# A change to a kernel

A Trainium2 kernel in raw Bass. Each change is traced through the code before it is run; then its result is given, and at the end why.

## The inputs

From the reference program:

~~~python
kernel_name = 'mk_early_fusion_d2_tok_img256_r4_02622d'
~~~

The reference program's inputs, by name, type and shape:

~~~text
x: float32 [8, 3, 64, 64]
txt: float32 [8, 77, 64]
L0_tok_ln1_g: float32 [192]
L0_tok_ln1_b: float32 [192]
L0_tok_W1: float32 [192, 64]
L0_tok_b1: float32 [64]
L0_tok_ln2_g: float32 [64]
L0_tok_ln2_b: float32 [64]
L0_tok_Wp1: float32 [64, 64]
L0_tok_bp1: float32 [64]
L0_tok_lnp_g: float32 [64]
L0_tok_lnp_b: float32 [64]
L0_tok_Wp2: float32 [64, 64]
L0_tok_bp2: float32 [64]
L0_attn_ln_g: float32 [64]
L0_attn_ln_b: float32 [64]
L0_attn_w_qkv: float32 [64, 768]
L0_attn_w_out: float32 [256, 64]
L0_attn_b_out: float32 [64]
L0_attn_res_kernel: float32 [8, 1, 33, 1]
L0_ffn_Wr: float32 [64, 8]
L0_ffn_br: float32 [8]
L0_ffn_ln_g: float32 [8, 64]
L0_ffn_ln_b: float32 [8, 64]
L0_ffn_W1: float32 [8, 64, 256]
L0_ffn_b1: float32 [8, 256]
L0_ffn_W2: float32 [8, 256, 64]
L0_ffn_b2: float32 [8, 64]
L1_attn_e: float32 [4, 512, 64]
L1_attn_p: float32 [512, 64]
L1_attn_ln_scale: float32 [64]
L1_attn_W_q: float32 [8, 64, 64]
L1_attn_W_k: float32 [8, 64, 64]
L1_attn_W_v: float32 [8, 64, 64]
L1_attn_W_o: float32 [64, 512]
L1_attn_gamma: float32 [1, 8, 1, 1]
L1_ffn_sW1: float32 [64, 64]
L1_ffn_sb1: float32 [64]
L1_ffn_sW2: float32 [64, 128]
L1_ffn_sb2: float32 [128]
L1_ffn_sW3: float32 [128, 64]
L1_ffn_sb3: float32 [64]
L1_ffn_eW1: float32 [4, 64, 128]
L1_ffn_eb1: float32 [4, 128]
L1_ffn_eW2: float32 [4, 128, 64]
L1_ffn_eb2: float32 [4, 64]
L1_ffn_eW3: float32 [4, 64, 64]
L1_ffn_eb3: float32 [4, 64]
L1_ffn_gW: float32 [64, 4]
L1_ffn_gb: float32 [4]
~~~

## The kernel

This version passes the check below. Parts that the changes do not touch are left out, as marked.

~~~python
from contextlib import ExitStack
import numpy as np
import concourse.bass as bass
from concourse import mybir
F32 = mybir.dt.float32
F32R = mybir.dt.float32r
ALU = mybir.AluOpType
ACT = mybir.ActivationFunctionType
AX = mybir.AxisListType
B = 8
D = 64
NI = 64
# ... lines 13 to 19 left out
NL = LM - ZL + 1
# ... lines 21 to 25 left out
DH = 32
# ... lines 27 to 33 left out
SW = NL + DH
ITERS = 6
# ... lines 36 to 85 left out
LOOP2 = ["f_x", "f_xw", "f_as", "f_pq", "f_pk", "f_v", "f_s3", "f_s1", "f_t3", "f_w", "f_t1", "f_q", "f_ka", "f_kd",
         "f_vu", "f_m3", "f_nm3", "f_mm1", "f_sub1", "f_e3", "f_e1", "f_p3", "f_z3", "f_r3", "f_w0", "f_z1", "f_e10",
         "f_p1", "f_pt", "f_m0", "f_y0", "f_m1", "f_m2", "f_sa", "f_n", "f_td", "f_st", "f_u", "f_o", "f_oo", "f_out",
# ... lines 89 to 92 left out
def program(nc, xpatch, txt, w1, ln1, vec, mat, wide, const, out):
    with ExitStack() as ctx:
# ... lines 95 to 102 left out
            done = [sems.pop(name) for name in list(sems) if name != "loaded"]
            nc.clear_and_free_semaphores(done)
            nc.all_engine_barrier()
        PS = ctx.enter_context(nc.psum_tensor("PS", [128, 8, 512], F32))
# ... lines 107 to 135 left out
        s_load = sem("loaded")
# ... lines 137 to 146 left out
        def atb(name, i, o, n, k):
            return i * (2 * n) + (o * n + k + 1 + FREE.get(name, 0))
# ... lines 149 to 156 left out
        def need(eng, *waits):
            for name, value in waits:
                eng.wait_ge(sem(name), value)
            eng.wait_ge(s_load, 16)
# ... lines 161 to 265 left out
        S = ExitStack()
# ... lines 267 to 469 left out
        S = ExitStack()
# ... lines 471 to 475 left out
        AS = ts("AS", [KP, 2, H, SW])
# ... lines 477 to 485 left out
        ST = ts("ST", [KP, H, SW])
        SA = ts("SA", [NL, H, SW])
        NN = ts("NN", [KP, H, SW])
        TD = ts("TD", [NL, H, SW])
# ... lines 490 to 606 left out
        HALVES = 2 * ITERS
        TAPS_AT = (0, 3, 2, 2, 1, 1, 1, 1, 0, 4, 0, 2)
        assert sum(TAPS_AT) == HALO + 1
        heads4 = lambda x: x.rearrange("p (g n) -> p g n", g=4)
        SMALL = slice(NL, SW)
        with nc.Block() as block:
            @block.sync
            def _(sp):
                started(sp, LOOP2)
                sp.sem_inc(sem("f_started"), 1)
            @block.tensor
            def _(pe):
                def front(i, o, k):
                    a = o % 2
                    if k == 0:
                        need(pe, ("f_x", atb("f_x", i, o, 1, 1)), ("f_pt", atb("f_pt", i, o, 3, 0)))
                        for j in range(4):
                            last = nc.tensor.matmul(PS[:, j // 2, (j % 2) * UL:(j % 2 + 1) * UL],
                                                    MA[0:KP, W_QKV + j * 128:W_QKV + (j + 1) * 128],
                                                    XS[:, :], start=True, stop=True)
                            if j % 2:
                                last.then_inc(sem("f_pk" if j == 3 else "f_pq"), 1)
                    elif k == 1:
                        need(pe, ("f_x", atb("f_x", i, o, 1, 1)))
                        for t in range(2):
                            last = nc.tensor.matmul(PS[0:UT, 2, t * 256:(t + 1) * 256], XS[:, t * UT:(t + 1) * UT],
                                                    MA[0:KP, W_QKV + 512:W_QKV + 768], start=True, stop=True)
                        last.then_inc(sem("f_v"), 1)
                    elif k in (2, 3):
                        for u in (2 * k - 4, 2 * k - 3):
                            if u == 0:
                                need(pe, ("f_q", atb("f_q", i, o, 1, 1)), ("f_ka", atb("f_ka", i, o, 1, 1)),
                                     ("f_kd", atb("f_kd", i, o, 1, 1)))
                            elif u == 2:
                                need(pe, ("f_vu", atb("f_vu", i, o, 1, 1)))
                            elif u == 3:
                                need(pe, ("f_e3", atb("f_e3", i, o, 4, 1)))
                            nc.tensor.matmul(PS[0:KP, u % 3, 0:2 * U].rearrange("p (g n) -> p g n", g=2),
                                             QM[:, u // 2, U:UL], KM[:, u // 2, u % 2 * 2:u % 2 * 2 + 2, 0:U],
                                             start=True, stop=True).then_inc(sem("f_s3"), 1)
                    elif k in (4, 5):
                        for u in (2 * k - 8, 2 * k - 7):
                            if u < 3:
                                need(pe, ("f_e3", atb("f_e3", i, o, 4, u + 2)))
                            else:
                                need(pe, ("f_sub1", atb("f_sub1", i, o, 4, 1)))
                            nc.tensor.matmul(PS[0:UT, (u + 1) % 3, 0:4 * KP].rearrange("p (g n) -> p g n", g=4),
                                             QM[:, u // 2, u % 2 * UT:(u % 2 + 1) * UT], KM[:, u // 2, :, U:UL],
                                             start=True, stop=True).then_inc(sem("f_s1"), 1)
                    elif k in (6, 7):
                        for u in (2 * k - 12, 2 * k - 11):
                            if u < 3:
                                need(pe, ("f_sub1", atb("f_sub1", i, o, 4, u + 2)))
                            else:
                                need(pe, ("f_p3", atb("f_p3", i, o, 4, 1)))
                            for g in range(2):
                                for t in range(2):
                                    c = (2 * g + t) * KP
                                    last = nc.tensor.transpose(PS[0:UT, (u + 2) % 3, c:c + KP],
                                                               E3[:, 2 * u + g, t * UT:(t + 1) * UT], ident[0:KP, 0:KP])
                            last.then_inc(sem("f_t3"), 1)
                    elif k == 8:
                        need(pe, ("f_p3", atb("f_p3", i, o, 4, 4)))
                        for h in range(H):
                            for t in range(2):
                                last = nc.tensor.matmul(PS[0:NL, 0, h * DH:(h + 1) * DH], P3[:, h, t, 0:NL],
                                                        VU[:, t, h * DH:(h + 1) * DH], start=t == 0, stop=t == 1)
                        last.then_inc(sem("f_w"), 1)
                    elif k in (10, 11):
                        for u in ((0, 1) if k == 10 else (2,)):
                            if u == 0:
                                need(pe, ("f_p1", atb("f_p1", i, o, 1, 1)))
                            elif u == 2:
                                need(pe, ("f_w0", atb("f_w0", i, o, 1, 1)))
                            for h in range(3 * u, min(3 * u + 3, H)):
                                for t in range(2):
                                    c = h % 3 * U + t * UT
                                    last = nc.tensor.transpose(PS[0:NL, (u + 1) % 3, c:c + KP], P1[:, 2 * h + t, :],
                                                               ident[0:KP, 0:KP])
                            last.then_inc(sem("f_t1"), 1)
                def taps(j0, j1):
                    for j in range(j0, j1):
                        c = j % 2 * D
                        nc.tensor.matmul(PS[c:c + D, 3, 0:NP], TAP[:, j, :], XW[:, 2 * j:2 * j + NP],
                                         start=j < 2, stop=j == HALO - 1, skip_group_check=True)
                def start(i, o):
                    a = o % 2
                    need(pe, ("f_as", atb("f_as", i, o, 1, 1)), ("f_w0", atb("f_w0", i, o, 1, 1)))
                    for q in range(2):
                        for h in range(4 * q, 4 * q + 4):
                            last = nc.tensor.matmul(PS[0:NL, 4 + q, (h % 4) * SW:(h % 4 + 1) * SW],
                                                    AS[:, a, h, 0:NL], AS[:, a, h, :], start=True, stop=True)
                        last.then_inc(sem("f_m0"), 1)
                def body(i, o, ahead):
                    j = 0
                    for it in range(ITERS):
                        for n in range(2):
                            for q in range(2):
                                c0 = NL if n and it == ITERS - 1 else 0
                                if n:
                                    need(pe, ("f_n", atb("f_n", i, o, HALVES, 2 * it + q + 1)))
                                elif it:
                                    need(pe, ("f_st", atb("f_st", i, o, HALVES, 2 * it - 1 + q)))
                                else:
# ... lines 711 to 717 stand in the diff
                            if ahead:
                                front(i, o + 1, k)
                            if TAPS_AT[k]:
                                if j == 0:
                                    need(pe, ("f_xw", atb("f_xw", i, o, 1, 1)), ("f_res", atb("f_res", i, o, 1, 0)))
                                taps(j, j + TAPS_AT[k])
                                j += TAPS_AT[k]
                    if ahead:
                        start(i, o + 1)
                    need(pe, ("f_u", atb("f_u", i, o, 1, 1)), ("f_pt", atb("f_pt", i, o, 3, 3)))
                    for h in range(H):
                        r, hh = h % 4, h // 4
                        last = nc.tensor.matmul(PS[32 * r:32 * r + 32, 6, hh * U:(hh + 1) * U], UU[:, h, :], PT[:, o, h, :],
                                                start=True, stop=True)
                    last.then_inc(sem("f_o"), 1)
                    need(pe, ("f_oo", atb("f_oo", i, o, 1, 1)))
                    for t in range(2):
                        wo = WI[:, X_WO + t * D:X_WO + (t + 1) * D]
                        nc.tensor.matmul(PS[0:D, 3, 0:COPIES * NI], wo,
                                         OO[:, t, 0:NI].unsqueeze(1).broadcast_to([128, COPIES, NI]),
                                         start=False, stop=False, skip_group_check=True)
                        last = nc.tensor.matmul(PS[0:D, 3, COPIES * NI:N], wo, OO[:, t, NI:NI + NX],
                                                start=False, stop=t == 1, skip_group_check=True)
                    last.then_inc(sem("f_out"), 1)
                pe.wait_ge(sem("f_started"), 1)
                for k in range(HALVES):
                    front(0, 0, k)
                start(0, 0)
                batches(pe, body)
            @block.scalar
            def _(act):
                def front(i, o, k):
                    a = o % 2
                    if k == 0:
                        need(act, ("f_pq", atb("f_pq", i, o, 1, 1)))
                        nc.scalar.copy(QM[:, :, :], PS[:, 0, 0:2 * UL].rearrange("p (j n) -> p j n", j=2)
                                       ).then_inc(sem("f_q"), 1)
                        need(act, ("f_pk", atb("f_pk", i, o, 1, 1)))
                        for r in (2, 3):
                            rows = slice(32 * r, 32 * r + 32)
                            last = nc.scalar.copy(KM[rows, :, r, :], PS[rows, 1, 0:2 * UL].rearrange("p (j n) -> p j n", j=2))
                        last.then_inc(sem("f_ka"), 1)
                    elif k in (2, 3):
                        for u in (2 * k - 4, 2 * k - 3):
                            need(act, ("f_nm3", atb("f_nm3", i, o, 4, u + 1)))
                            for g in range(2):
                                h = 2 * u + g
                                last = nc.scalar.activation(E3[0:NL, h, :], PS[0:NL, u % 3, g * U:(g + 1) * U], ACT.Exp,
                                                            scale=SC, bias=M3[:, h:h + 1], accum_out=Z3[:, 1, h:h + 1])
                            last.then_inc(sem("f_e3"), 1)
                    elif k in (6, 7):
                        if k == 6:
                            need(act, ("f_sub1", atb("f_sub1", i, o, 4, 4)))
                            nc.scalar.activation(E1_[:, :, :, :], E1_[:, :, :, :], ACT.Exp, scale=SC).then_inc(sem("f_e1"), 1)
                        for u in (2 * k - 12, 2 * k - 11):
                            need(act, ("f_t3", atb("f_t3", i, o, 4, u + 1)))
                            nc.scalar.copy(P3[0:UT, 2 * u:2 * u + 2, :, :].rearrange("p g t n -> p (g t n)"),
                                           PS[0:UT, (u + 2) % 3, 0:4 * KP]).then_inc(sem("f_p3"), 1)
                    elif k in (10, 11):
                        for u in ((0, 1) if k == 10 else (2,)):
                            need(act, ("f_t1", atb("f_t1", i, o, 3, u + 1)))
                            n = min(3, H - 3 * u)
                            nc.scalar.copy(PT[0:NL, a, 3 * u:3 * u + n, :].rearrange("p g n -> p (g n)"),
                                           PS[0:NL, (u + 1) % 3, 0:n * U]).then_inc(sem("f_pt"), 1)
                def body(i, o, ahead):
                    for q in range(2):
                        need(act, ("f_m0", atb("f_m0", i, o, 2, q + 1)))
                        both = heads4(PS[0:NL, 4 + q, 0:4 * SW])
                        nc.scalar.mul(ST[0:NL, 4 * q:4 * q + 4, 0:NL], both[:, :, 0:NL], RCK[:, 0:1])
                        nc.scalar.copy(ST[0:NL, 4 * q:4 * q + 4, SMALL], both[:, :, SMALL]).then_inc(sem("f_y0"), 1)
                    for it in range(ITERS):
                        c0 = NL if it == ITERS - 1 else 0
                        for q in range(2):
                            if it:
                                need(act, ("f_st", atb("f_st", i, o, HALVES, 2 * it - 1 + q)))
                            else:
                                need(act, ("f_y0", atb("f_y0", i, o, 2, q + 1)))
                            nc.scalar.mul(SA[:, 4 * q:4 * q + 4, c0:SW], ST[0:NL, 4 * q:4 * q + 4, c0:SW], S_D
                                          ).then_inc(sem("f_sa"), 1)
                        if ahead:
                            front(i, o + 1, 2 * it)
                            front(i, o + 1, 2 * it + 1)
                    need(act, ("f_st", atb("f_st", i, o, HALVES, HALVES)))
# ... lines 801 to 804 left out
                for k in range(HALVES):
# ... lines 806 to 808 left out
            def _(pool):
# ... lines 810 to 822 left out
                def body(i, o, ahead):
# ... lines 824 to 828 left out
                    for it in range(ITERS):
                        c0 = NL if it == ITERS - 1 else 0
                        for q in range(2):
                            need(pool, ("f_sa", atb("f_sa", i, o, HALVES, 2 * it + q + 1)),
                                 ("f_n", atb("f_n", i, o, HALVES, 2 * it + q + 1)))
                            nc.gpsimd.tensor_tensor(TD[:, 4 * q:4 * q + 4, c0:SW], SA[:, 4 * q:4 * q + 4, c0:SW],
                                                    NN[0:NL, 4 * q:4 * q + 4, c0:SW], ALU.subtract).then_inc(sem("f_td"), 1)
                        if ahead and it:
                            front(i, o + 1, 2 * it)
                pool.wait_ge(sem("f_started"), 1)
                for k in (0, 4, 8):
                    front(0, 0, k)
                batches(pool, body)
            @block.vector
            def _(dve):
                v = nc.vector
                def front(i, o, k):
                    a = o % 2
                    if k == 0:
                        need(dve, ("f_pk", atb("f_pk", i, o, 1, 1)))
                        for r in (0, 1):
                            rows = slice(32 * r, 32 * r + 32)
                            last = v.tensor_copy(KM[rows, :, r, :], PS[rows, 1, 0:2 * UL].rearrange("p (j n) -> p j n", j=2))
                        last.then_inc(sem("f_kd"), 1)
                    elif k == 1:
                        need(dve, ("f_v", atb("f_v", i, o, 1, 1)))
                        v.tensor_tensor(VU[0:UT, :, :], PS[0:UT, 2, :].rearrange("p (t n) -> p t n", t=2),
                                        CO[0:UT, C_KW:C_KW + 2].unsqueeze(2).broadcast_to([UT, 2, H * DH]),
                                        ALU.mult).then_inc(sem("f_vu"), 1)
                    elif k in (2, 3):
                        for u in (2 * k - 4, 2 * k - 3):
                            s3 = PS[0:NL, u % 3, 0:2 * U].rearrange("p (g n) -> p g n", g=2)
                            top = M3[:, 2 * u:2 * u + 2]
                            need(dve, ("f_s3", atb("f_s3", i, o, 4, u + 1)))
                            v.tensor_reduce(top, s3, AX.X, ALU.max).then_inc(sem("f_m3"), 1)
                            need(dve, ("f_m3", atb("f_m3", i, o, 4, u + 1)))
                            v.tensor_scalar(top, top, -SC, None, ALU.mult).then_inc(sem("f_nm3"), 1)
                    elif k in (4, 5):
                        for u in (2 * k - 8, 2 * k - 7):
                            s1 = PS[0:UT, (u + 1) % 3, 0:4 * KP].rearrange("p (g n) -> p g n", g=4)[:, :, 0:NL]
                            need(dve, ("f_s1", atb("f_s1", i, o, 4, u + 1)))
                            v.tensor_reduce(M1[:, u, :], s1, AX.X, ALU.max).then_inc(sem("f_mm1"), 1)
                            need(dve, ("f_mm1", atb("f_mm1", i, o, 4, u + 1)))
                            v.tensor_tensor(E1_[:, u // 2 * 4:u // 2 * 4 + 4, u % 2, :], s1,
                                            M1[:, u, :].unsqueeze(2).broadcast_to([UT, 4, NL]),
                                            ALU.subtract).then_inc(sem("f_sub1"), 1)
                    elif k == 6:
                        e1 = E1_[:, :, :, :].rearrange("p h t n -> p (h t) n")
                        need(dve, ("f_e1", atb("f_e1", i, o, 1, 1)))
                        v.tensor_reduce(Z1[:, 0, :], e1, AX.X, ALU.add).then_inc(sem("f_z1"), 1)
                        need(dve, ("f_z1", atb("f_z1", i, o, 3, 1)))
                        v.scalar_tensor_tensor(out=Z1[:, 1, :], in0=e1[:, :, 0], scalar=float(ZL - 1), in1=Z1[:, 0, :],
                                               op0=ALU.mult, op1=ALU.add).then_inc(sem("f_z1"), 1)
                    elif k == 7:
                        e1 = E1_[:, :, :, :].rearrange("p h t n -> p (h t) n")
                        need(dve, ("f_z1", atb("f_z1", i, o, 3, 2)))
                        v.reciprocal(Z1[:, 2, :], Z1[:, 1, :]).then_inc(sem("f_z1"), 1)
                        v.tensor_scalar(e1[:, :, 0], e1[:, :, 0], ROOT, None, ALU.mult).then_inc(sem("f_e10"), 1)
                        need(dve, ("f_e3", atb("f_e3", i, o, 4, 4)))
                        v.tensor_reduce(Z3[:, 0, :], E3[0:NL, :, 0:NI], AX.X, ALU.add).then_inc(sem("f_z3"), 1)
                    elif k == 8:
                        need(dve, ("f_z3", atb("f_z3", i, o, 4, 1)))
                        v.scalar_tensor_tensor(out=Z3[:, 2, :], in0=Z3[:, 0, :], scalar=float(COPIES - 1), in1=Z3[:, 1, :],
                                               op0=ALU.mult, op1=ALU.add).then_inc(sem("f_z3"), 1)
                        need(dve, ("f_z3", atb("f_z3", i, o, 4, 2)))
                        v.scalar_tensor_tensor(out=Z3[:, 3, :], in0=E3[0:NL, :, U - 1], scalar=float(PAD - 1), in1=Z3[:, 2, :],
                                               op0=ALU.mult, op1=ALU.add).then_inc(sem("f_z3"), 1)
                    elif k == 9:
                        need(dve, ("f_z3", atb("f_z3", i, o, 4, 3)))
                        v.reciprocal(Z3[:, 0, :], Z3[:, 3, :]).then_inc(sem("f_z3"), 1)
                        need(dve, ("f_z3", atb("f_z3", i, o, 4, 4)))
                        v.tensor_scalar(Z3[:, 2, :], Z3[:, 0, :], CO[0:NL, C_DV:C_DV + 1], None, ALU.mult
                                        ).then_inc(sem("f_r3"), 1)
                        need(dve, ("f_w", atb("f_w", i, o, 1, 1)), ("f_r3", atb("f_r3", i, o, 1, 1)))
                        v.tensor_tensor(AS[0:NL, a, :, SMALL], PS[0:NL, 0, 0:H * DH].rearrange("p (g n) -> p g n", g=H),
                                        Z3[:, 2, :].unsqueeze(2).broadcast_to([NL, H, DH]), ALU.mult).then_inc(sem("f_w0"), 1)
                def body(i, o, ahead):
                    for it in range(ITERS):
                        c0 = NL if it == ITERS - 1 else 0
                        for q in range(2):
                            need(dve, ("f_m1", atb("f_m1", i, o, HALVES, 2 * it + q + 1)))
                            v.scalar_tensor_tensor(out=NN[0:NL, 4 * q:4 * q + 4, :], in0=ST[0:NL, 4 * q:4 * q + 4, :],
                                                   scalar=N_S, in1=heads4(PS[0:NL, 4 + q, 0:4 * SW]),
                                                   op0=ALU.mult, op1=ALU.add).then_inc(sem("f_n"), 1)
                        if ahead:
                            front(i, o + 1, 2 * it)
                        for q in range(2):
                            need(dve, ("f_m2", atb("f_m2", i, o, HALVES, 2 * it + q + 1)),
# ... lines 917 to 923 stand in the diff
                            front(i, o + 1, 2 * it + 1)
                    b = bass.ds(i * 2 + o, 1)
                    flat = lambda x: x.rearrange("p a n -> p (a n)")
                    need(dve, ("f_out", atb("f_out", i, o, 1, 1)))
                    v.tensor_tensor(flat(HT[0:D, b, 0:COPIES * NI]).rearrange("p (r n) -> p r n", r=COPIES),
                                    PS[0:D, 3, 0:COPIES * NI].rearrange("p (r n) -> p r n", r=COPIES),
                                    flat(HX[:, b, 0:NI]).unsqueeze(1).broadcast_to([D, COPIES, NI]), ALU.add
                                    ).then_inc(sem("f_hx"), 1)
                    v.tensor_tensor(flat(HT[0:D, b, COPIES * NI:N]), PS[0:D, 3, COPIES * NI:N], flat(HX[:, b, NI:NI + NX]),
                                    ALU.add).then_inc(sem("f_hx"), 1)
                    need(dve, ("f_hx", atb("f_hx", i, o, 2, 2)))
                    v.tensor_tensor(flat(HT[0:D, b, 0:N]), PS[D:128, 3, 0:N], flat(HT[0:D, b, 0:N]), ALU.add
                                    ).then_inc(sem("f_res"), 1)
                dve.wait_ge(sem("f_started"), 1)
                for k in range(HALVES):
                    front(0, 0, k)
                batches(dve, body)
        phase_over()
        S.close()
        first.close()
        XM = sb("XM", [128, B + 1, NP], F32R)
        XR = sb("XR", [D, B, NP])
        XN = sb("XN", [D, B, NP])
        WR = sb("WR", [TT, B * NT, E0])
        WT = sb("WT", [128, B, NP], F32R)
        def chunk(t, c, p=D):
            return t[0:p, :, :].rearrange("p b n -> p (b n)")[:, CH * c:CH * (c + 1)]
        def router_pe(pe, tag, weights, n, ready):
            per = CH // TT
            assert CH % TT == 0
            for k in range(B * NT):
                if k % per == 0:
                    pe.wait_ge(ready, k // per + 1)
                last = nc.tensor.matmul(PS[0:TT, 7, k * n:(k + 1) * n], XR[:, k // NT, k % NT * TT:(k % NT + 1) * TT],
                                        weights, start=True, stop=True)
            last.then_inc(sem(tag + "_logit"), 1)
        def router_turn(pe, tag, n):
            pe.wait_ge(sem(tag + "_w"), 1)
            for k in range(B * NT):
                last = nc.tensor.transpose(PS[0:n, 1 + k // 5, k % 5 * TT:(k % 5 + 1) * TT], WR[:, k, 0:n],
                                           ident[0:TT, 0:TT])
            last.then_inc(sem(tag + "_turned"), 1)
        def router_act(act, tag, n, gates):
            act.wait_ge(sem(tag + "_sub"), 1)
            nc.scalar.activation(RE[:, :, 0:n], RD[:, :, 0:n], ACT.Exp).then_inc(sem(tag + "_exp"), 1)
            if gates:
                act.wait_ge(sem(tag + "_gsub"), 1)
                nc.scalar.activation(RE[:, :, 0:n], RD[:, :, 0:n], ACT.Exp).then_inc(sem(tag + "_gexp"), 1)
            act.wait_ge(sem(tag + "_turned"), 1)
            for q in range(5):
                w = min(5, B * NT - 5 * q) * TT
                nc.scalar.copy(WT[0:n, :, :].rearrange("p b n -> p (b n)")[:, 5 * TT * q:5 * TT * q + w],
                               PS[0:n, 1 + q, 0:w]).then_inc(sem(tag + "_wt"), 1)
        def router_dve(dve, tag, bias, n, gates):
            v = nc.vector
            K = B * NT
            steps = [0]
            def step(ins):
                ins.then_inc(sem(tag + "_step"), 1)
                steps[0] += 1
                dve.wait_ge(sem(tag + "_step"), steps[0])
            wide = lambda x: x.unsqueeze(2).broadcast_to([TT, K, n])
            iota = CO[0:TT, C_IOTA:C_IOTA + n].unsqueeze(1).broadcast_to([TT, K, n])
            L, D_, T, O1, O2 = (x[:, :, 0:n] for x in (RL, RD, RT, R1, R2))
            dve.wait_ge(sem(tag + "_logit"), 1)
            step(v.tensor_tensor(L, PS[0:TT, 7, 0:K * n].rearrange("p (k n) -> p k n", n=n),
                                 bias.unsqueeze(1).broadcast_to([TT, K, n]), ALU.add))
            step(v.tensor_reduce(RM[:, 0, :], L, AX.X, ALU.max))
            v.tensor_tensor(D_, L, wide(RM[:, 0, :]), ALU.subtract).then_inc(sem(tag + "_sub"), 1)
            top = RM[:, 0, :]
            for k, hot in enumerate((O1, O2)):
                step(v.tensor_tensor(T, L, wide(top), ALU.is_lt))
                step(v.scalar_tensor_tensor(out=T, in0=T, scalar=100.0, in1=iota, op0=ALU.mult, op1=ALU.add))
                step(v.tensor_reduce(RM[:, 1, :], T, AX.X, ALU.min))
                step(v.tensor_tensor(hot, iota, wide(RM[:, 1, :]), ALU.is_equal))
                if k == 0:
                    step(v.scalar_tensor_tensor(out=L, in0=hot, scalar=-1e30, in1=L, op0=ALU.mult, op1=ALU.add))
                    step(v.tensor_reduce(RM[:, 2, :], L, AX.X, ALU.max))
                    top = RM[:, 2, :]
            step(v.tensor_tensor(O1, O1, O2, ALU.add))
# ... lines 1004 to 1060 left out
        S = ExitStack()
# ... lines 1062 to 1133 left out
        S = ExitStack()
# ... lines 1135 to 1390 left out
        S = ExitStack()
# ... lines 1392 to 1586 left out
~~~

## The check

Each version is built for the chip and then run in the instruction-level simulator with its race detector on. The run must end, and the outputs must be finite and agree with the reference within bounds. A version can fail by a data race, a semaphore race, a deadlock, NaN or inf, wrong values, a read of memory that it has not written, or a refusal by the build. The simulator fills memory that was never written with NaN and refuses most reads of bytes that still belong to an earlier tile.

## Change 1, to the kernel above

~~~diff
--- before.py
+++ after.py
@@ -711,7 +711,7 @@
                                     need(pe, ("f_y0", atb("f_y0", i, o, 2, q + 1)))
                                 x = NN if n else ST
                                 for h in range(4 * q, 4 * q + 4):
-                                    last = nc.tensor.matmul(PS[0:NL, 4 + 2 * n + q, (h % 4) * SW + c0:(h % 4 + 1) * SW],
+                                    last = nc.tensor.matmul(PS[0:NL, 4 + q, (h % 4) * SW + c0:(h % 4 + 1) * SW],
                                                             x[:, h, 0:NL], x[:, h, c0:SW], start=True, stop=True)
                                 last.then_inc(sem("f_m2" if n else "f_m1"), 1)
                             k = 2 * it + n
@@ -917,7 +917,7 @@
                                  ("f_td", atb("f_td", i, o, HALVES, 2 * it + q + 1)))
                             v.scalar_tensor_tensor(
                                 out=ST[0:NL, 4 * q:4 * q + 4, c0:SW],
-                                in0=heads4(PS[0:NL, 6 + q, 0:4 * SW])[:, :, c0:SW],
+                                in0=heads4(PS[0:NL, 4 + q, 0:4 * SW])[:, :, c0:SW],
                                 scalar=S_M, in1=TD[:, 4 * q:4 * q + 4, c0:SW],
                                 op0=ALU.mult, op1=ALU.add).then_inc(sem("f_st"), 1)
                         if ahead:
~~~

### Trace

1. Hunk 1: the tensor engine's matmul in `body` moves its PSUM bank from `4 + 2 * n + q` to `4 + q`. For n=1 (the product counted by `f_m2`) the bank goes from 6/7 to 4/5; n=0 stays on 4/5. Hunk 2: the vector engine's `f_st` instruction reads `PS[0:NL, 4 + q, ...]` instead of bank 6/7. Shapes, semaphores and `c0` do not change.

2. Legality. The matmul output is still columns `(h % 4) * SW + c0` to `(h % 4 + 1) * SW` of one bank, the same extents that n=0 uses there. The `f_st` instruction has one PSUM input and SBUF `TD`, as before. Each matmul has `start=True, stop=True`, so nothing accumulates across h or n. No build problem arises.

3. Trip it=0, q=0, bank 4. `start` writes it and raises `f_m0`. The scalar engine reads it twice, the second read raising `f_y0`. M1 waits `("f_y0", ... q + 1)` and then writes bank 4 (`f_m1`). The vector engine reads it and raises `f_n`. M2 waits `("f_n", ... 2 * it + q + 1)`, count 1, so its new write to bank 4 follows the M1 read. The vector engine waits for `f_m2` count 1 and then reads. Inside this trip the reuse is ordered.

4. Trip it=1, q=0. M1 waits `("f_st", ... 2 * it - 1 + q)`, count 1, which is the increment on the instruction that reads M2 of it=0 from bank 4. For q=1 the count is 2 and the bank is 5. At it=3 the counts are 5 and 6, again the M2 reads of it=2. So the wait that protected `ST` also closes the bank reuse between iterations.

5. Last trip, it=5. M1 goes to bank 4 after `f_st` count 9. M2 for q=0 waits `f_n` count 11 and for q=1 count 12, with c0=NL, and they write banks 4 and 5. The vector engine must then read them at `f_st` counts 11 and 12. Which tensor-engine instruction is the next to write bank 4, and does it wait for `f_st` 11?

6. The next writer is `if ahead: start(i, o + 1)`, straight after the loop. It writes `PS[0:NL, 4 + q, (h % 4) * SW:(h % 4 + 1) * SW]`, covering the columns M2 has just filled. Besides the wait on `loaded` that `need` adds, its only waits are `("f_as", atb("f_as", i, o, 1, 1)), ("f_w0", atb("f_w0", i, o, 1, 1))`, for batch o+1. In the passing code the last reader of bank 4 was the `f_n` instruction, which M2 had already awaited; now it is the `f_st` instruction.

7. Could `f_w0` imply `f_st` 11? It is raised in the vector engine's `front` at k==9, called as `front(i, o + 1, 2 * it + 1)` with it=4. That precedes the it=5 `f_st` instructions, so it gives no order.

8. Could `f_as` imply it? Its producer is not among the printed fronts of the scalar or vector engine; GpSimd's front (lines 810 to 822) is left out. GpSimd's prologue runs k in `(0, 4, 8)`, and its body's last printed call is `front(i, o + 1, 2 * it)`, at most k=10, following its own `f_td`, with no `f_st` wait shown. The vector engine's `f_st` still has to follow that `f_td`. No printed line makes it a fence.

9. Between M2 and `start` the tensor engine runs `front(i, o + 1, 11)`, which waits `f_w0`, and `taps`, whose waits occur only at j == 0. Neither covers `f_st`. The wait on `f_u`, which comes after `f_st` HALVES on the scalar engine, stands after `start`. Bank 6 for the `f_o` matmul lies behind `f_u`, so that place is sound, and banks 6/7 otherwise fall idle in the loop.

10. The window is wide: the it=5 read also needs `f_td` from GpSimd, which itself needs `f_sa` and `f_n`, while `start` needs only signals from the previous trip. The Trainium skill's PSUM page says a tensor-engine write and a vector-engine access to the same bank and quadrant must be separated by a semaphore, and the hardware does not arbitrate.

11. Does `ahead` occur? The prologue fronts and starts only batch (0, 0), so later batches need `ahead` true; `batches` itself is left out. No circular wait was added, as both edits leave all waits alone.

12. Forecast: steps 3 and 4 are ordered, but the pipelined `start(i, o + 1)` overwrites banks 4 and 5 unordered against the vector engine's last `f_st` reads. Wrong values could follow, but the unordered write and read are met first, by the race detector.

Verdict before the run: it fails with a data race (chance of passing: 4 in 100).

### Result

The version failed with a data race.

~~~text
PsumBankConflict: PSUM bank conflict (core 0): DVE READ(PS) and the earlier PE WRITE(PS) both use PSUM bank 4, partitions 0-31, and nothing orders them: the earlier instruction is PE instruction #422 and engine DVE is only synchronized with PE instructions through #409.
Prior Instruction I-1135 :  PE Matmult out=[dt.float32@PS_set+2294:[[4096, 91], [1, 123]]] in=[dt.float32@AS_set+1230:[[1968, 96], [1, 123]], dt.float32@AS_set+1230:[[1968, 96], [1, 91]]] start_tensor_calc=True stop_tensor_calc=True tile_size=(128, 128) tile_position=(0, 0) 
Current Instruction I-3102 : DVE TensorScalarPtr wait:S[loaded]>=16 out=[dt.float32@ST_set+91:[[984, 91], [123, 4], [1, 32]]] in=[dt.float32@PS_set+2139:[[4096, 91], [123, 4], [1, 32]], -0.7693463561232157, dt.float32@TD_set+91:[[984, 91], [123, 4], [1, 32]]] op0=AluOpType.mult reverse0=False op1=AluOpType.add reverse1=False apply_transpose=False is_tensor_scalar_addr=False is_scalar_tensor_tensor=True is_tensor_tensor_scan=False negate_second_output=False  update:S[f_st]++1
~~~

## Trying a fix

Step 6 found this. PE #422 is a `start` matmul, its output at 2294 = 4 * 512 + 2 * 123; the DVE read at 2139 = 2048 + 91 is the last `f_st` of q=0. `start(i, o + 1)` must follow both `f_st` reads, banks 4 and 5.

~~~diff
--- before.py
+++ after.py
@@ -724,4 +724,5 @@
                                 j += TAPS_AT[k]
                     if ahead:
+                        need(pe, ("f_st", atb("f_st", i, o, HALVES, HALVES)))
                         start(i, o + 1)
                     need(pe, ("f_u", atb("f_u", i, o, 1, 1)), ("f_pt", atb("f_pt", i, o, 3, 3)))
~~~

Count 12 of batch o stands after both last reads, and the scalar engine already awaits the same value. Those reads need `f_m2`, `f_td`, `f_sa` and `f_n`, all raised without `start(i, o + 1)`, so no circular wait appears. `start(0, 0)` has no earlier reader in this phase and stays as it is. The left-out `batches` and the loop form of the wait are the remaining, small risk. Chance of passing: 93 in 100.

The patched version passed the check.

The run confirms that the race is gone; the patched version was not run on a chip. The patch cures the fault and keeps the whole change. It adds slightly more order than needed: `start` writes bank 4 after the 12th `f_st` increment, though the 11th already ends that bank's last read, so the overlap of the q=0 `start` matmuls with the q=1 read of bank 5 is given up.

## Why change 1 failed

Before the change `f_st` read bank 6 or 7, and the last readers of banks 4 and 5 were the `f_n` instructions, which the second product awaits. The rule that decides the case is in the message and on the Trainium skill's PSUM page: two engines' accesses to one bank and quadrant need an order. A chip can be harmed: a same-bank overlap raises `PSUM_COLLISION` with wrong reads, and an earlier overwrite gives wrong values (not run).

The trace in hindsight. Step 6 decided it, naming `start(i, o + 1)` and the missing `f_st` wait; step 7 rightly removed `f_w0` as a fence.

Step 2 is false in "the same extents that n=0 uses there": at it=5 the second product starts at column NL = 91 of each head, while n=0 starts at 0.

Step 10's "needs only signals from the previous trip" is unsupported for `f_as`, whose producer is left out. Step 8 rested on the same gap, and step 9's safety of bank 6 on the unprinted producer of `f_u`.

The failing run settles that `f_as` gives no order here, and that `ahead` occurs: the racing `start` reads `AS` with a=1, so it is the call made ahead during batch o=0, while the prologue's `start(0, 0)` has a=0.

To carry over. When two products of a pipelined loop are folded into one PSUM bank, find the new last reader in the final trip and check that the next batch's first write, issued ahead, is ordered after that reader, directly or through other waits, and not only after its own inputs.
